# A change to a kernel

A Trainium2 kernel in raw Bass. Each change is traced through the code before it is run; then its result is given, and at the end why.

## The inputs

From the reference program:

~~~python
kernel_name = 'mk_decoder_postln_d2_seqx_r8_69ca25'
~~~

The reference program's inputs, by name, type and shape:

~~~text
x: float32 [4, 256, 256]
ctx_512: float32 [4, 256, 64]
L0_attn_w_q: float32 [256, 2048]
L0_attn_b_q: float32 [2048]
L0_attn_w_k: float32 [256, 2048]
L0_attn_b_k: float32 [2048]
L0_attn_w_v: float32 [256, 2048]
L0_attn_b_v: float32 [2048]
L0_attn_w_o: float32 [2048, 256]
L0_attn_b_o: float32 [256]
L0_xattn_Wq: float32 [64, 64]
L0_xattn_Wk: float32 [64, 64]
L0_xattn_gamma_raw: float32 []
L0_ffn_weight: float32 [256, 256]
L0_ffn_scale: float32 [256]
L0_ffn_expert_masks: float32 [32, 256, 256]
L0_ffn_router_w: float32 [32, 256]
L1_attn_Wq: float32 [256, 2048]
L1_attn_Wk: float32 [256, 512]
L1_attn_Wv: float32 [256, 512]
L1_attn_Wo: float32 [2048, 256]
L1_attn_head_scale: float32 [1, 16, 1, 1]
L1_xattn_W_k: float32 [64, 64]
L1_xattn_b_k: float32 [64]
L1_xattn_ln_gamma: float32 [256]
L1_xattn_ln_beta: float32 [256]
L1_ffn_w_router: float32 [256, 16]
L1_ffn_we1: float32 [16, 256, 128]
L1_ffn_we3: float32 [16, 256, 128]
L1_ffn_we2: float32 [16, 128, 256]
L1_ffn_ws1: float32 [256, 512]
L1_ffn_ws3: float32 [256, 512]
L1_ffn_ws2: float32 [512, 256]
~~~

## The kernel

This version passes the check below. Parts that the changes do not touch are left out, as marked.

~~~python
import concourse.bass as bass
from concourse import mybir
from contextlib import ExitStack
F32 = mybir.dt.float32
F32R = mybir.dt.float32r
BF16 = mybir.dt.bfloat16
ALU = mybir.AluOpType
ACT = mybir.ActivationFunctionType
AX = mybir.AxisListType
P = 128
B, T, D = 4, 256, 256
NT = B * T // P
# ... lines 13 to 15 left out
BANK = 512
# ... lines 17 to 19 left out
PASS_STEPS, STEPS = HEADS // 2, GROUP // 2
PAIRS_OF_HEADS = 2 * PASS_STEPS
SCALE = DH ** -0.5
DC = 64
EPS = 1e-5
EXPERTS0 = 32
# ... lines 26 to 29 left out
HALF_TILES = (range(0, NT // 2), range(NT // 2, NT))
# ... lines 31 to 62 left out
        sb = lambda name, shape, dt=F32: ctx.enter_context(nc.sbuf_tensor(name, shape, dt))
# ... lines 64 to 69 left out
        c.sim = sb("sim", [P, NT, T])
# ... lines 71 to 81 left out
        c.small = sb("small", [P, 2, KC * D])
# ... lines 83 to 93 left out
        c.raw = {n: sb(f"raw_{n}", [DH, GROUP, D] if n == "o" else [P, KC, GROUP * DH]) for n in "qkvo"}
        c.spare = sb("spare", [P, 4, 2 * BANK])
        c.masks = Masks(c)
        c.grouping = Grouping(c, sb)
# ... lines 98 to 108 left out
LOW = slice(DC, 2 * DC)
# ... lines 110 to 114 left out
def keep_warm(c, count, bank=3):
# ... lines 116 to 118 left out
class Beginning:
    def __init__(self, c):
        self.c, self.nc, self.a = c, c.nc, c.a
    def __enter__(self):
        c = self.c
        self.memory = ExitStack()
        sb = lambda name, shape, dt=F32: self.memory.enter_context(c.nc.sbuf_tensor(f"su_{name}", shape, dt))
# ... lines 126 to 132 left out
        S = lambda name: c.sem(f"su_{name}")
        self.s_x = [S(f"x{h}") for h in range(2)]
# ... lines 135 to 169 left out
    def load_x(self, sp, h):
        sp.dma_start(self.c.x[:, 4 * h:4 * h + 4], self.a["x"][2 * h:2 * h + 2].rearrange("b (t p) d -> p (b t) d", p=P)).then_inc(self.s_x[h], 16)
    def turn_x(self, pe, h):
        c = self.c
        pe.wait_ge(self.s_x[h], 16)
# ... lines 175 to 245 left out
    def high(self, act):
# ... lines 247 to 254 left out
        small = c.banks[2][:, 0:3 * DC].rearrange("k (i n) -> k i n", i=3)
        nc.scalar.activation(self.wt[:, :, 0], small, ACT.Copy)
        nc.scalar.activation(self.wt[:, :, 1], small, ACT.Copy)
        nc.scalar.activation(c.rt[:, :, :, 0], again(c.banks[2][:, 256:256 + KC * EXPERTS0].rearrange("p (k e) -> p k e", k=KC), EXPERTS0), ACT.Copy).then_inc(self.s_small_hi, 1)
# ... lines 259 to 266 left out
        for b in range(B):
            act.wait_ge(self.s_scores, b + 1)
            src = c.banks[1 + b][:].rearrange("p (h n) -> p h n", h=2)
            nc.scalar.activation(c.sim[:, 2 * b:2 * b + 2], src, ACT.Copy, scale=1.0 / 16).then_inc(self.s_sim, 1)
# ... lines 271 to 276 left out
    def low_x(self, dve, h):
        for k in range(KC):
            dve.wait_ge(self.s_x_hi, KC * h + k + 1)
            self.nc.vector.tensor_tensor(self.c.xt_lo[:, k, self.half(h)], self.c.banks[3 + k][:], f32(self.c.xt_hi[:, k, self.half(h)]), ALU.subtract).then_inc(self.s_x_lo, 1)
# ... lines 281 to 294 left out
    def low_others(self, dve):
        c, nc = self.c, self.nc
        for h in range(2):
            dve.wait_ge(self.s_ctx_hi, h + 1)
            nc.vector.tensor_tensor(self.ctxt_lo[:, self.half(h)], c.banks[h][:], f32(self.ctxt_hi[:, self.half(h)]), ALU.subtract).then_inc(self.s_ctx_lo, 1)
        dve.wait_ge(self.s_small_hi, 1)
        small = c.banks[2][LOW, 0:3 * DC].rearrange("k (i n) -> k i n", i=3)
        nc.vector.tensor_tensor(self.wt[LOW, :, 0], small, f32(self.wt[LOW, :, 0]), ALU.subtract)
        nc.vector.tensor_tensor(self.wt[LOW, :, 1], small, f32(self.wt[LOW, :, 1]), ALU.subtract)
        nc.vector.tensor_tensor(c.rt[:, :, :, 1], again(c.banks[2][:, 256:256 + KC * EXPERTS0].rearrange("p (k e) -> p k e", k=KC), EXPERTS0),
                                f32(c.rt[:, :, :, 0]), ALU.subtract).then_inc(self.s_small_lo, 1)
        self.low_x(dve, 1)
    def low_products(self, dve):
# ... lines 308 to 317 left out
        for h in range(2):
            dve.wait_ge(self.s_rows, h + 1)
            nc.vector.tensor_tensor(c.kv[:, 4 * h:4 * h + 4], c.banks[4 - 4 * h][:].rearrange("p (t n) -> p t n", t=4),
                                    c.rows[:, ROW_BK, 0:P].unsqueeze(1).broadcast_to([P, 4, P]), ALU.add).then_inc(self.s_kv, 1)
    def gamma(self, dve):
# ... lines 323 to 329 left out
        nc.vector.tensor_scalar(c.quarter[:], c.gamma[:], 0.25, None, ALU.mult).then_inc(self.s_ready, 1)
# ... lines 331 to 336 left out
class AttentionWeights:
    def __init__(self, c, layer):
        self.c, self.layer, self.rope = c, layer, layer == 1
# ... lines 340 to 344 left out
    def __enter__(self):
        self.memory = ExitStack()
        sb = lambda name, shape, dt=F32: self.memory.enter_context(self.c.nc.sbuf_tensor(f"a{self.layer}_{name}", shape, dt))
        S = lambda name: self.c.sem(f"a{self.layer}_{name}")
        shape = {n: [P, KC, self.width[n]] for n in "qkv"} | {"o": [DH, GROUP, D]}
        self.raw = {n: self.c.raw[n][:] if n == "o" else self.c.raw[n][:, :, 0:self.width[n]] for n in "qkvo"}
# ... lines 351 to 370 left out
    def units(self, s):
        if self.rope:
            first, ahead = s % PASS_STEPS == 0, s % STEPS and (s + 1) % PASS_STEPS
# ... lines 374 to 378 left out
        if self.rope and n in "qk":
            return (self.s_raw_odd if g % 2 else self.s_raw)[n], (g // 2 + 1) * 16
        return self.s_raw[n], (g + 1) * 16
    def gather(self, pool, half):
        for i in range(STAGES):
            pool.wait_ge(self.s_stored[i], 16 * stored(i, half))
        for t in HALF_TILES[half]:
            place = self.c.grouping.place[:, t:t + 1]
            self.c.nc.gpsimd.indirect_dma_start(self.got[t], None, self.c.y_sorted[half], bass.IndirectOffsetOnAxis(place, 0)).then_inc(self.s_got[t], 16)
# ... lines 388 to 398 left out
    def root(self, pool, half):
# ... lines 400 to 403 left out
        nc.gpsimd.tensor_tensor(norm.rstd[:, part], norm.shifted[:, part], self.c.half_neg[:, part], ALU.pow).then_inc(norm.s_rstd, 1)
# ... lines 405 to 408 left out
    def first_loads(self, sp, which="kqvo"):
# ... lines 410 to 416 left out
    def split(self, pool, parts, done):
        nc = self.c.nc
        for hi, lo, raw in parts:
            n = self.own.inc(nc.gpsimd.tensor_tensor(hi, raw, self.c.one[:].unsqueeze(1).broadcast_to(list(raw.shape)), ALU.mult))
        pool.wait_ge(self.own.sem, n)
        for hi, lo, raw in parts:
            last = nc.gpsimd.tensor_tensor(lo, raw, f32(hi), ALU.subtract)
        last.then_inc(done, 1)
# ... lines 425 to 442 left out
    def second_splits(self, pool):
        self.split_all(pool, "v", 0, self.s_split_v)
class Masks:
    PAIRS, RAW = EXPERTS0 // 2, 2
    def __init__(self, c):
        self.c, self.nc = c, c.nc
# ... lines 449 to 458 stand in the diff
        if pair == 0:
            sp.wait_ge(self.s_spare, 1)
        elif pair >= self.RAW:
            sp.wait_ge(self.s_masked, pair - self.RAW + 1)
        for e in range(2):
            sp.dma_start(self.raw[pair % self.RAW][:, e], self.c.a["L0_ffn_expert_masks"][2 * pair + e].rearrange("(k p) i -> p k i", p=P)).then_inc(self.s_raw[pair % self.RAW], 16)
    def mask(self, pool, pair):
        pool.wait_ge(self.s_raw[pair % self.RAW], (pair // self.RAW + 1) * 32)
        wide = self.c.tern[:].unsqueeze(1).broadcast_to([P, 2, KC, D])
        self.nc.gpsimd.tensor_tensor(self.masked[pair], self.raw[pair % self.RAW], wide, ALU.mult).then_inc(self.s_masked, 1)
NORM_STEP, TURN_STEP = 4, 5
KEEP_STEP, KEPT_STEP, FIRST_NORM_STEP, X_STEP, FLAT_STEP, LOGITS_STEP, RANK_STEP = 6, 8, 9, 10, 11, 12, 13
# ... lines 471 to 485 left out
        if not rope and s in EARLY:
# ... lines 487 to 498 left out
def attention(c, layer, weights, beginning=None):
    nc, a = c.nc, c.a
    rope = layer == 1
    KH, units = weights.KH, weights.units
    s_raw, s_split_proj, s_split_v, s_split_o = weights.s_raw, weights.s_split_proj, weights.s_split_v, weights.s_split_o
    LAST = PAIRS_OF_HEADS - 1
# ... lines 505 to 521 left out
    with ExitStack() as ctx:
        sb = lambda name, shape, dt=F32: ctx.enter_context(nc.sbuf_tensor(f"a{layer}_{name}", shape, dt))
# ... lines 524 to 539 left out
        S = lambda name: c.sem(f"a{layer}_{name}")
# ... lines 541 to 548 left out
        if not rope:
            s_tanh, s_kept, s_kept_t, s_residual = S("tanh"), S("kept"), S("kept_t"), S("residual")
# ... lines 551 to 562 left out
        def _(sp):
# ... lines 564 to 570 left out
            for g in range(1, LAST_GROUP + 1):
# ... lines 572 to 586 left out
                if not rope and g == 1:
                    sp.dma_start(grouping.numbers[:], a["numbers"][:, 0:HALF_NT]).then_inc(grouping.s_numbers, 16)
# ... lines 589 to 592 left out
        def _(pool):
# ... lines 594 to 611 left out
            def ternary():
                pool.wait_ge(c.s_ffn_weight, 16)
                nc.gpsimd.tensor_scalar(c.clipped[:], c.ffn_weight[:], 2.0, 1.0, ALU.mult, ALU.min)
                pool.drain()
                nc.gpsimd.tensor_scalar(c.ffn_weight[:], c.clipped[:], -1.0, 12582912.0, ALU.max, ALU.add)
                pool.drain()
                nc.gpsimd.tensor_scalar(c.tern[:], c.ffn_weight[:], -12582912.0, None, ALU.add)
# ... lines 619 to 630 stand in the diff
            whole = c.one[:].broadcast_to([P, NTOK])
            values = c.kv[:].rearrange("p t n -> p (t n)")
            weighted = values
            def split_keys(part):
                if part == 0:
                    nc.gpsimd.tensor_tensor(c.kv_hi[:].rearrange("p t n -> p (t n)"), values, whole, ALU.mult)
                    nc.gpsimd.tensor_scalar(c.kvt_mean[:], c.kvt_sum[:], -1.0 / T, None, ALU.mult)
# ... lines 638 to 647 left out
                elif part == 3:
# ... lines 649 to 651 left out
                    nc.gpsimd.tensor_tensor(c.kvg_lo[:], weighted, f32(c.kvg_hi[:]), ALU.subtract).then_inc(c.masks.s_spare, 1)
# ... lines 653 to 660 left out
                weights.gather(pool, 1)
            for s in range(LAST + 1):
                if not rope and s % STEPS:
# ... lines 664 to 678 stand in the diff
                    split_o(s // STEPS)
                if s % STEPS == 0 and s < LAST - 1 and not rope:
                    split_v(s // STEPS + 1)
                if not rope and s == 0:
                    pool.wait_ge(c.s_rows, 4 * 16)
                    nc.gpsimd.tensor_tensor(c.x[:], c.x[:], c.rows[:, ROW_BO].unsqueeze(1).broadcast_to([P, NT, D]), ALU.add).then_inc(s_residual, 1)
                if rope and s == NORM_STEP - 1:
                    weights.root(pool, 1)
                if not rope and s % STEPS and s // STEPS < 4:
                    split_keys(s // STEPS)
                if not rope:
# ... lines 690 to 695 stand in the diff
                n = number[step, s, u]
                if n >= RING:
                    pe.wait_ge(s_taken, n - RING + 1)
# ... lines 699 to 797 left out
            def last_output(heads):
                pe.wait_ge(s_split_o, LAST_GROUP + 1)
                pe.wait_ge(s_taken, taken("pv", LAST - 1 + (heads.stop - 1) // 2, (heads.stop - 1) % 2))
                for u in range(2):
                    pe.wait_ge(s_exp, LAST * NT + B + 2 * u)
# ... lines 803 to 818 left out
            def kept_transposes(half):
                pe.wait_ge(s_kept, half + 1)
                if half:
                    pe.wait_ge(s_taken, taken("pv", LAST, 1))
# ... lines 823 to 859 left out
            for s in range(LAST + 1):
# ... lines 861 to 869 left out
                first = 1 if rope and count else 2
# ... lines 871 to 978 left out
        def _(dve):
# ... lines 980 to 1005 left out
            def peaks(s):
                for i in range(3):
# ... lines 1008 to 1010 left out
                    mask = c.causal[:, 2 - width // P:].rearrange("p m k -> p (m k)")
# ... lines 1012 to 1020 left out
            def pv(s):
                for j in range(2):
# ... lines 1023 to 1029 left out
                    nc.vector.scalar_tensor_tensor(ot_lo[:, at], ring_bank("pv", s, j)[:], factor, f32(ot_hi[:, at]), op,
                                                   ALU.subtract).then_inc(s_taken, 1)
            def turn():
                for k in range(KC):
                    dve.wait_ge(weights.s_turn_hi, k + 1)
                    nc.vector.tensor_tensor(c.xt_lo[:, k, HALF:], ring_bank("turn", 0, k)[:], f32(c.xt_hi[:, k, HALF:]), ALU.subtract).then_inc(s_taken, 1)
# ... lines 1036 to 1041 left out
            def threshold(tile, begin, end):
                if rope or tile >= NT:
                    return
                if begin == 0:
                    nc.vector.tensor_copy(work[0][:], c.sim[:, tile])
                for op in range(begin, end):
# ... lines 1048 to 1050 left out
                        nc.vector.max(top8[:], work[r % 2][:])
                    elif r < ROUNDS - 1:
                        nc.vector.match_replace(work[1 - r % 2][:], top8[:], work[r % 2][:], -3e38)
# ... lines 1054 to 1060 stand in the diff
            def search(ops):
                for op in range(searched[0], searched[0] + ops):
                    threshold(SEARCHED[op // (2 * ROUNDS)], op % (2 * ROUNDS), op % (2 * ROUNDS) + 1)
                searched[0] += ops
            def middle(half):
                dve.wait_ge(s_tanh, half + 1)
                nc.vector.tensor_scalar(doubled[half], doubled[half], 1.0, c.quarter[:], ALU.add, ALU.mult)
            def keep(half, tiles):
# ... lines 1069 to 1072 left out
                if tiles.stop == HALF_TILES[half].stop:
                    last.then_inc(s_kept, 1)
            def symmetric(half):
                for u in range(B // 2):
                    b = 2 * half + u
                    dve.wait_ge(s_kept_t, b + 1)
                    rows = c.sim[:, 2 * b:2 * b + 2].rearrange("p t n -> p (t n)")
                    bank = c.banks[4 + b] if half else ring_bank("kept", 0, u)
                    last = nc.vector.tensor_tensor(rows, rows, bank[:], ALU.add)
# ... lines 1082 to 1098 stand in the diff
                    grouping.norm1.moments(dve, lambda t: c.x[:, t], 0)
                elif s == X_STEP:
                    for k in range(KC):
                        dve.wait_ge(s_early_hi, k + 1)
                        nc.vector.tensor_tensor(c.xt_lo[:, k, 0:HALF], ring_bank("turn", 0, k)[:], f32(c.xt_hi[:, k, 0:HALF]), ALU.subtract).then_inc(s_taken, 1)
                elif s == FLAT_STEP:
                    dve.wait_ge(grouping.s_flat, 1)
                    nc.vector.memset(grouping.total[:], 0.0).then_inc(s_taken, 1)
# ... lines 1107 to 1138 left out
            for s in range(LAST + 1):
# ... lines 1140 to 1152 left out
                if not late:
# ... lines 1154 to 1167 left out
                    if s < LAST - 1 and not (rope and count):
# ... lines 1169 to 1171 left out
                if late:
                    for u in range(1, count):
                        if u == 2:
                            inverses(s + 1)
# ... lines 1176 to 1181 stand in the diff
                    if not rope and s == 1:
                        dve.wait_ge(s_residual, 1)
                if s % STEPS and s < LAST:
# ... lines 1185 to 1189 left out
                            search(BETWEEN)
                        output(s // STEPS, u, ring_bank("o", s // STEPS, u))
                if rope and s % STEPS and s < NORM_STEP:
# ... lines 1193 to 1200 stand in the diff
                output(LAST_GROUP, u, c.banks[u])
class Norm:
    def __init__(self, c, name, sb, summed=False):
# ... lines 1204 to 1207 left out
        self.stats, self.mv = sb(f"{name}_stats", [P, NT, 6]), sb(f"{name}_mv", [P, NT, 2])
        self.shifted, self.rstd = sb(f"{name}_shifted", [P, NT]), sb(f"{name}_rstd", [P, NT])
# ... lines 1210 to 1219 left out
    def means(self, pool):
        for half in range(2):
            part = slice(HALF_TILES[half].start, HALF_TILES[half].stop)
            pool.wait_ge(self.s_sum, half + 1)
            self.nc.gpsimd.tensor_scalar(self.neg_mean[:, part], self.sums[:, part], -1.0 / D, None, ALU.mult).then_inc(self.s_mean, 1)
# ... lines 1225 to 1245 left out
    def apply(self, dve, half, s_done):
        self.wait(dve, half)
        for t in HALF_TILES[half]:
            x = self.c.x[:, t]
            mean, op = (self.neg_mean[:, t:t + 1], ALU.add) if self.summed else (self.mv[:, t, 0:1], ALU.subtract)
            self.nc.vector.tensor_scalar(x, x, mean, self.rstd[:, t:t + 1], op, ALU.mult).then_inc(s_done, 1)
class Transposed:
# ... lines 1253 to 1266 left out
    def dve(self, dve, halves=range(2)):
        for n, h, k in self.order(halves):
            dve.wait_ge(self.s_hi, self.base + n + 1)
            cols = slice(h * HALF, (h + 1) * HALF)
            self.nc.vector.tensor_tensor(self.c.xt_lo[:, k, cols], self.c.banks[4 + n][:], f32(self.c.xt_hi[:, k, cols]), ALU.subtract).then_inc(self.s_lo, 1)
    def wait(self, pe, half=1):
# ... lines 1273 to 1275 left out
class Router:
    def __init__(self, c, name, sb, w, experts, raw_banks, out, flat=None):
        self.c, self.nc, self.w, self.experts, self.raw_banks, self.out = c, c.nc, w, experts, raw_banks, out
        self.flat = flat if flat is not None else sb(f"{name}_flat", [2 * experts, NTOK])[:]
        self.s_raw, self.s_flat, self.s_logits = (c.sem(f"{name}_{n}") for n in ("raw", "flat", "logits"))
# ... lines 1281 to 1284 left out
        for half, bank in enumerate(self.raw_banks):
# ... lines 1286 to 1299 left out
    def act(self, act):
        for half, bank in enumerate(self.raw_banks):
            act.wait_ge(self.s_raw, half + 1)
            self.nc.scalar.activation(self.flat[:, half * HALF:(half + 1) * HALF], bank[0:2 * self.experts], ACT.Copy).then_inc(self.s_flat, 1)
SLOTS0 = 64
TILES0 = 39
CHUNK = BANK // SLOTS0
HALF_CHUNKS = -(-TILES0 // CHUNK)
CHUNKS = 2 * HALF_CHUNKS
HALF_NT = NT // 2
# ... lines 1310 to 1315 left out
class Grouping:
    def __init__(self, c, sb):
        self.c, self.nc = c, c.nc
        self.norm1, self.norm2 = (Norm(c, f"b_norm{i}", sb) for i in (1, 2))
        self.place, self.gain = sb("place", [P, NT], mybir.dt.uint32), sb("gain", [P, NT])
        self.numbers, self.chosen = sb("numbers", [P, HALF_NT, EXPERTS0]), sb("chosen", [P, HALF_NT + 1, EXPERTS0], BF16)
# ... lines 1322 to 1339 stand in the diff
        row = self.c.sim[0:1, HALF_NT * h:HALF_NT * h + 3].rearrange("p t n -> p (t n)").bitcast(BF16)
        return row[:, 0:TILES0 * EXPERTS0].rearrange("p (j e) -> p j e", e=EXPERTS0)
    def turn(self, pe, h, k, bank, done):
        pe.wait_ge(self.s_x, HALF_NT * (h + 1))
        for t in range(HALF_NT):
            last = self.nc.tensor.transpose(bank[:, t * P:(t + 1) * P], self.c.x[:, HALF_NT * h + t, k * P:(k + 1) * P], self.c.ident[:])
        last.then_inc(done, 1)
    def raw(self, pe, h, bank):
# ... lines 1348 to 1353 left out
    def logits(self, pe, h, bank):
# ... lines 1355 to 1359 left out
    def rank(self, pe, h, bank):
        pe.wait_ge(self.s_chosen, h + 1)
        out = bank[:, 0:(HALF_NT + 1) * EXPERTS0]
        self.nc.tensor.matmul(out, self.earlier[:], self.chosen[:].rearrange("p t e -> p (t e)"), start=True, stop=False)
        for t in range(HALF_NT):
            later = HALF_NT - t
            last = self.nc.tensor.matmul(out[:, (t + 1) * EXPERTS0:], self.every[:], self.chosen[:, t:t + 1].broadcast_to([P, later, EXPERTS0]),
                                         start=False, stop=t == HALF_NT - 1)
        last.then_inc(self.s_rank, 1)
    def flatten(self, act, h, bank):
# ... lines 1370 to 1378 stand in the diff
        for t in HALF_TILES[h]:
            where = bass.IndirectOffsetOnAxis(self.place[:, t:t + 1], 0)
            self.nc.gpsimd.indirect_dma_start(self.c.sorted_rows[h], where, self.c.x[:, t], None).then_inc(self.s_scattered[h], 16)
    def constants(self, dve):
        nc = self.nc
        nc.vector.memset(self.chosen[:, HALF_NT], 0.0)
        nc.vector.memset(self.every[:], 1.0)
        nc.vector.memset(self.ones[:], 1.0)
        nc.vector.memset(self.magic[:, 0:1], MAGIC)
        nc.vector.memset(self.magic[:, 1:2], -MAGIC)
        nc.vector.memset(self.tile_expert[:, TILES0:], 0.0)
        nc.vector.tensor_scalar(self.earlier[:], self.c.causal[:, 1], 0.0, None, ALU.is_lt)
        dve.wait_ge(self.s_numbers, 16)
        nc.vector.tensor_copy(self.tile_number[:, 0:EXPERTS0], self.numbers[0:1, 0])
        nc.vector.tensor_scalar(self.tile_number[:, EXPERTS0:], self.numbers[0:1, 0, 0:TILES0 + 1 - EXPERTS0], float(EXPERTS0), None, ALU.add)
        dve.drain()
        nc.vector.tensor_scalar(self.numbers[:], self.numbers[:], -float(EXPERTS0), None, ALU.add)
    def first_norm(self, dve, h, tiles):
        c = self.c
        self.norm1.wait(dve, h)
        for t in tiles:
            self.nc.vector.scalar_tensor_tensor(c.x[:, t], c.x[:, t], self.norm1.rstd[:, t:t + 1], c.sim[:, t], ALU.mult, ALU.add)
    def second_moments(self, dve, h):
        dve.drain()
        self.norm2.moments(dve, lambda t: self.c.x[:, t], h)
    def second_norm(self, dve, h, tiles):
        c, norm2 = self.c, self.norm2
        norm2.wait(dve, h)
        for t in tiles:
            self.nc.vector.scalar_tensor_tensor(c.x[:, t], c.x[:, t], norm2.mv[:, t, 0:1], norm2.rstd[:, t:t + 1].broadcast_to([P, D]), ALU.subtract, ALU.mult).then_inc(self.s_x, 1)
    def wide(self, v):
# ... lines 1410 to 1454 stand in the diff
        self.nc.vector.reciprocal(self.gain[:, HALF_NT * h:HALF_NT * (h + 1)], self.total[:])
    def compare(self, dve, h):
        nc = self.nc
        dve.drain()
        nc.vector.tensor_tensor(self.hits(h), self.through[0:1].unsqueeze(1).broadcast_to([1, TILES0, EXPERTS0]),
                                self.tile_number[:, 0:TILES0].unsqueeze(2).broadcast_to([1, TILES0, EXPERTS0]), ALU.is_le)
    def find(self, dve, h):
        nc = self.nc
        dve.drain()
        nc.vector.tensor_reduce(self.tile_expert[:, 0:TILES0], self.hits(h), AX.X, ALU.add)
        dve.drain()
        nc.vector.tensor_scalar(self.tile_expert[:, 0:TILES0], self.tile_expert[:, 0:TILES0], float(EXPERTS0 - 1), float(D), ALU.min, ALU.mult)
        dve.drain()
        nc.vector.tensor_copy(self.column[h][:], self.tile_expert[:]).then_inc(self.s_column, 1)
def graph_and_masked_experts(c, weights):
    nc, a = c.nc, c.a
    PAIRS = EXPERTS0 // 2
    YBANKS, YSTEPS, SIDE = 3, CHUNKS * CHUNK // 2, c.banks[3]
    grouping = c.grouping
    with ExitStack() as ctx:
        sb = lambda name, shape, dt=F32: ctx.enter_context(nc.sbuf_tensor(f"b_{name}", shape, dt))
# ... lines 1476 to 1480 left out
        masked, s_masked = c.masks.masked, c.masks.s_masked
        w = sb("w", [P, KC, EXPERTS0, D], F32R)
        w_flat = w[:].rearrange("p k e d -> p (k e d)")
        homes = [c.kvt[:], flat_of(c.kv[:])] + [c.spare[:, i] for i in range(4)]
# ... lines 1485 to 1488 left out
        S = lambda name: c.sem(f"b_{name}")
# ... lines 1490 to 1505 left out
        def _(sp):
            def store(r):
# ... lines 1508 to 1510 left out
                first = half * HALF_CHUNKS * CHUNK
                rows = slice((tiles.start - first) * SLOTS0, (tiles.stop - first) * SLOTS0)
                sp.dma_start(c.y_sorted[half][rows].rearrange("(u p) d -> p u d", p=SLOTS0),
                             staged[r % STAGES][:, 0:len(tiles) * D].rearrange("p (u d) -> p u d", d=D)).then_inc(s_stored[r % STAGES], 16)
            def load(q):
                if q in TAKEN_FROM:
                    sp.wait_ge(s_xt, XT + KC * (TAKEN_FROM[q] + 1))
                sp.dma_start(sorted_x[q], c.sorted_rows[q // HALF_CHUNKS][q % HALF_CHUNKS * BANK:(q % HALF_CHUNKS + 1) * BANK].rearrange("(t p) d -> p t d", p=P)).then_inc(s_sorted[load_of[q % HALF_CHUNKS]], 16)
            sp.wait_ge(c.s_added, c.added)
            for sem in c.finished:
                sp.sem_clear(sem)
            sp.wait_ge(s_masked, PAIRS)
            sp.wait_ge(grouping.s_scattered[0], 16 * HALF_NT)
            for q in range(0, 2):
                load(q)
            sp.wait_ge(s_turned, 8)
            for q in range(2, HALF_CHUNKS):
                load(q)
            sp.wait_ge(s_turned, PAIRS)
# ... lines 1530 to 1532 left out
            sp.wait_ge(grouping.s_scattered[1], 16 * HALF_NT)
# ... lines 1534 to 1547 left out
        def _(pool):
            grouping.norm1.root(pool, 1, factor=c.less_sq[:])
            grouping.norm2.root(pool, 1)
# ... lines 1551 to 1558 stand in the diff
            def turn(pair):
                pe.wait_ge(s_masked, pair + 1)
                if pair >= 2:
                    pe.wait_ge(s_w, pair - 1)
                bank = c.banks[pair % 2][:].bitcast(BF16)
# ... lines 1564 to 1578 left out
            def products(q):
                pe.wait_ge(s_xt_lo, XT + KC * (q + 1))
                half, first_tile = q // HALF_CHUNKS, q % HALF_CHUNKS * CHUNK
# ... lines 1582 to 1589 stand in the diff
                    if j % 2 == 0 and m >= YBANKS:
                        pe.wait_ge(s_y, m - YBANKS + 1)
                    out = c.banks[m % YBANKS][0:SLOTS0, j % 2 * D:(j % 2 + 1) * D]
                    at = chunk_cols(q).start + j * SLOTS0
                    for k in range(KC):
                        moving = w_flat[:, bass.ds(columns[j] + k * EXPERTS0 * D, D)]
                        nc.tensor.matmul(out, c.xt_hi[:, k, at:at + SLOTS0], moving, start=k == 0, stop=False)
# ... lines 1597 to 1607 left out
            grouping.raw(pe, 1, SIDE)
            for pair in range(14, PAIRS):
                turn(pair)
            grouping.logits(pe, 1, SIDE)
            pe.wait_ge(grouping.s_column, 1)
            pe.wait_ge(s_w, PAIRS)
            turn_chunk(0)
# ... lines 1615 to 1620 stand in the diff
            turned3.wait(pe, 0)
        @block.scalar
        def _(act):
            def copied(pair):
                act.wait_ge(s_turned, pair + 1)
                nc.scalar.activation(w[:, :, 2 * pair:2 * pair + 2], c.banks[pair % 2][:].bitcast(BF16).rearrange("p (k e d) -> p k e d", k=KC, e=2), ACT.Copy).then_inc(s_w, 1)
            def high(q):
                if q >= 2:
                    act.wait_ge(s_out, CHUNK // 2 * (q - 1))
# ... lines 1630 to 1632 left out
            def evict(m):
# ... lines 1634 to 1638 left out
                nc.scalar.activation(staged[r % STAGES][:, part:part + width], c.banks[m % YBANKS][0:SLOTS0, 0:width], ACT.Copy).then_inc(s_y, 1)
# ... lines 1640 to 1659 left out
        def _(dve):
            def low(q):
                for k, bank in enumerate(chunk_banks(q)):
                    dve.wait_ge(s_xt_hi, XT + KC * q + k + 1)
# ... lines 1664 to 1673 stand in the diff
                nc.vector.tensor_tensor(c.xt_lo[:, k, HALF:], c.banks[6 + k][:], f32(c.xt_hi[:, k, HALF:]), ALU.subtract).then_inc(s_xt_lo, 1)
            grouping.choose(dve, 1, SIDE, s_done)
            low(0)
            low(1)
            grouping.put(dve, 1, SIDE, s_done)
# ... lines 1679 to 1690 left out
def cross_and_experts(c):
# ... lines 1692 to 1696 left out
    with ExitStack() as ctx:
        sb = lambda name, shape, dt=F32: ctx.enter_context(nc.sbuf_tensor(f"d_{name}", shape, dt))
# ... lines 1699 to 1706 left out
        logits = sb("logits", [P, NT, EXPERTS1])
        best, others, more = sb("best", [P, NT, 8]), sb("others", [P, NT, EXPERTS1]), sb("more", [P, NT, EXPERTS1])
        above, likely = sb("above", [P, NT, EXPERTS1]), sb("likely", [P, NT, EXPERTS1])
        total, weight = sb("total", [P, NT]), sb("weight", [P, NT])
        gate, primed = sb("gate", [P, NT, PIECES]), sb("primed", [P, 1])
        raw = [sb(f"raw{i}", [P, 3, D]) for i in range(2)]
# ... lines 1713 to 1715 left out
        S = lambda name: c.sem(f"d_{name}")
# ... lines 1717 to 1728 left out
        def _(sp):
            sp.wait_ge(c.s_added, c.added)
            sp.dma_start(wr[:], a["L1_ffn_w_router"].rearrange("(k p) e -> p k e", p=P)).then_inc(s_wr, 16)
            def load(j, done, first, third, second):
                sp.wait_ge(s_split_up, done)
                sp.dma_start(raw[j][:, 0].rearrange("p (k n) -> p k n", k=KC), first).then_inc(s_raw_up[j], 16)
                sp.dma_start(raw[j][:, 1].rearrange("p (k n) -> p k n", k=KC), third).then_inc(s_raw_up[j], 16)
                sp.wait_ge(s_split_down, done)
                sp.dma_start(raw[j][:, 2], second).then_inc(s_raw_down[j], 16)
# ... lines 1738 to 1750 left out
        def _(pool):
# ... lines 1752 to 1759 left out
            def split(j, part, done):
# ... lines 1761 to 1763 left out
                nc.gpsimd.tensor_tensor(w_lo[j][:, part], raw[j][:, part], f32(w_hi[j][:, part]), ALU.subtract).then_inc(done, 1)
# ... lines 1765 to 1772 left out
            def low(i, j):
                for half in range(2):
                    pool.wait_ge(s_h_hi, i * 4 + (2 * j + half + 1))
                    cols = slice(half * HALF, (half + 1) * HALF)
                    nc.gpsimd.tensor_tensor(h_lo[j][:, cols], act_full[j][:, cols], f32(h_hi[j][:, cols]), ALU.subtract).then_inc(s_h_lo, 1)
# ... lines 1778 to 1858 left out
        def _(act):
# ... lines 1860 to 1877 left out
            nc.scalar.activation(likely[:], above[:], ACT.Exp).then_inc(s_likely, 1)
# ... lines 1879 to 1892 left out
        def _(dve):
# ... lines 1894 to 1899 left out
            nc.vector.tensor_tensor(wr_split[:, :, :, 1], again(wr[:], EXPERTS1), f32(wr_split[:, :, :, 0]), ALU.subtract).then_inc(s_wr_lo, 1)
# ... lines 1901 to 1903 left out
            for h in range(2):
                dve.wait_ge(s_ot_hi, h + 1)
                cols = slice(h * HALF, (h + 1) * HALF)
                nc.vector.tensor_tensor(ot[LOW, cols], c.banks[h][LOW], f32(ot[LOW, cols]), ALU.subtract).then_inc(s_ot_lo, 1)
            for half in range(2):
# ... lines 1909 to 1917 left out
                nc.vector.tensor_scalar(peak[:, part], peak[:, part], -1.0, None, ALU.mult).then_inc(s_peak, 1)
            for half in range(2):
                part = slice(HALF_TILES[half].start, HALF_TILES[half].stop)
                dve.wait_ge(s_exp, HALF_TILES[half].stop)
# ... lines 1922 to 1930 left out
            wide = lambda v: v.broadcast_to([P, NT, EXPERTS1])
# ... lines 1932 to 1937 left out
            nc.vector.tensor_tensor(above[:], logits[:], wide(best[:, :, 0:1]), ALU.subtract).then_inc(s_above, 1)
# ... lines 1939 to 1957 left out
            flat = gate[:].rearrange("p t e -> p (t e)")
            def hidden(i, j):
                for half in range(2):
# ... lines 1961 to 1963 left out
                    nc.vector.tensor_tensor(act_full[j][:, cols], silu[:, half], c.banks[2 * half + 1][:], ALU.mult).then_inc(s_h, 1)
# ... lines 1965 to 1992 left out
def constants():
    import numpy as np
    freq = (1.0 / np.float32(10000.0) ** (np.arange(0, DH, 2, dtype=np.float32) / np.float32(DH))).astype(np.float32)
    angle = np.arange(T, dtype=np.float32)[None, :] * freq[:, None]
    cos, sin = np.cos(angle).astype(np.float32), np.sin(angle).astype(np.float32)
    return {
        "ident": np.eye(P, dtype=np.float32),
        "causal": np.triu(np.full((P, P), -1e30, np.float32), 1),
        "numbers": np.tile(np.arange(EXPERTS0, dtype=np.float32), (P, NT, 1)),
        "cos": np.concatenate([cos, cos]),
        "sin": np.concatenate([sin, -sin]),
    }
# ... lines 2005 to 2020 left out
~~~

## The check

Each version is built for the chip and then run in the instruction-level simulator with its race detector on. The run must end, and the outputs must be finite and agree with the reference within bounds. A version can fail by a data race, a semaphore race, a deadlock, NaN or inf, wrong values, a read of memory that it has not written, or a refusal by the build. The simulator fills memory that was never written with NaN and refuses most reads of bytes that still belong to an earlier tile.

## Change 1, to the kernel above

~~~diff
--- before.py
+++ after.py
@@ -449,10 +449,10 @@
         as_pair = lambda ap: ap.rearrange("p (e k d) -> p e k d", e=2, k=KC)
         flat = lambda ap: ap.rearrange("p k n -> p (k n)")
         self.raw = [as_pair(flat(c.kv[:])), as_pair(c.kvt[:])]
-        homes = [flat(home).bitcast(BF16) for home in (c.spare[:], c.small[:], c.raw["v"][:], c.raw["o"][:], c.raw["q"][:])]
+        homes = [flat(home).bitcast(BF16) for home in (c.spare[:], c.small[:], c.raw["v"][:], c.raw["q"][:], c.raw["o"][:])]
         size = 2 * KC * D
         self.masked = [as_pair(home[:, at:at + size]) for home in homes for at in range(0, home.shape[-1], size)]
-        self.AFTER_VALUES, self.AFTER_OUTPUT = 10, 12
+        self.AFTER_VALUES, self.AFTER_QUERIES, self.AFTER_OUTPUT = 10, 12, 14
         self.s_raw = [c.sem(f"mask_raw{i}") for i in range(self.RAW)]
         self.s_spare, self.s_masked = c.sem("mask_spare"), c.sem("masked")
     def load(self, sp, pair):
@@ -619,12 +619,13 @@
                 nc.gpsimd.memset(c.minus_two[:], -2.0)
                 pool.drain()
                 nc.gpsimd.tensor_tensor(c.less_sq[:], c.one_less[:], c.minus_two[:], ALU.pow)
-            MASKED_AT = {10: (0, 1), 12: (2, 3), 13: (4, 5), 14: range(6, c.masks.AFTER_OUTPUT), LAST: range(c.masks.AFTER_OUTPUT, c.masks.PAIRS)}
+            MASKED_AT = {10: (0, 1), 12: (2, 3), 13: (4, 5), 14: range(6, c.masks.AFTER_QUERIES), LAST: range(c.masks.AFTER_OUTPUT, c.masks.PAIRS)}
             def masks(s):
                 for pair in MASKED_AT.get(s, ()):
                     if pair == 0:
                         pool.wait_ge(s_kept, 1)
                     if pair == c.masks.AFTER_OUTPUT:
+                        pool.wait_ge(s_kept, 2)
                         pool.drain()
                     c.masks.mask(pool, pair)
             batches = lambda ap: ap[:].rearrange("p (b t) -> p b t", b=B)
@@ -664,15 +665,17 @@
                     split_o(s // STEPS)
                 if rope and s % STEPS == 0 and s + 2 <= LAST:
                     rotate(s + 2)
-                if not rope and s == KEPT_STEP - 1:
+                if not rope and s == KEEP_STEP - 1:
                     ternary()
                     pool.drain()
                 if not rope and s == FIRST_NORM_STEP:
                     grouping.norm1.root(pool, 0, factor=c.less_sq[:])
+                    grouping.early_first_norm(pool)
                 if s + 3 <= LAST:
                     split_proj(s + 3)
                 if not rope and s == FIRST_NORM_STEP:
                     grouping.norm2.root(pool, 0)
+                    grouping.early_second_norm(pool)
                 if rope and s % STEPS and s + 2 <= LAST:
                     rotate(s + 2)
                 if rope and s % STEPS == 0:
@@ -690,6 +693,9 @@
                     masks(s)
                 if not rope and s == RANK_STEP + 1:
                     grouping.scatter(pool, 0)
+                    pool.drain()
+                    for pair in range(c.masks.AFTER_QUERIES, c.masks.AFTER_OUTPUT):
+                        c.masks.mask(pool, pair)
         @block.tensor
         def _(pe):
             def claim(step, s, u):
@@ -1054,7 +1060,7 @@
                     else:
                         nc.vector.tensor_copy(c.thr[:, tile:tile + 1], top8[:, (KEEP - 1) % 8:(KEEP - 1) % 8 + 1])
             PART, BETWEEN = 2 * ROUNDS // STEPS, 4
-            OPS = {KEEP_STEP: 5, KEPT_STEP: 2, FIRST_NORM_STEP: 0, X_STEP: 2, FLAT_STEP: 3, LOGITS_STEP: 2, RANK_STEP: 0, LAST - 1: 0, LAST: 0}
+            OPS = {KEEP_STEP: 5, KEPT_STEP: 2, FIRST_NORM_STEP: 2, X_STEP: 2, FLAT_STEP: 3, LOGITS_STEP: 0, RANK_STEP: 0, LAST - 1: 0, LAST: 0}
             FIRST_SEARCHED = NT // 2 - 1
             SEARCHED = [t for t in range(NT) if t != FIRST_SEARCHED]
             searched = [0]
@@ -1082,17 +1088,13 @@
                     if not half:
                         last.then_inc(s_taken, 1)
             def beside(s, u):
-                pair = range(2 * u, 2 * u + 2)
                 if s == KEEP_STEP and u == 0:
                     middle(0)
                 elif s == KEEP_STEP and u < 3:
                     keep(0, range(2 * u - 2, 2 * u))
-                elif s == FIRST_NORM_STEP and u < 2:
-                    grouping.first_norm(dve, 0, pair)
-                elif s == FIRST_NORM_STEP and u == 2:
+                elif s == FIRST_NORM_STEP and u == 0:
+                    dve.wait_ge(grouping.s_first, 1)
                     grouping.second_moments(dve, 0)
-                elif s == X_STEP and u < 2:
-                    grouping.second_norm(dve, 0, pair)
             def early(s):
                 if s == KEPT_STEP:
                     symmetric(0)
@@ -1176,6 +1178,11 @@
                         proj(s + 2, u)
                 if s == LAST - 1 or s < LAST and late and count < 3:
                     inverses(s + 1)
+                if not rope and s == LAST - 1:
+                    grouping.compare(dve, 0)
+                    grouping.find(dve, 0)
+                if not rope and s == KEEP_STEP - 2:
+                    grouping.constants(dve)
                 if rope and s == PASS_STEPS - 2:
                     for u in range(NT // 2):
                         values(1, u)
@@ -1193,8 +1200,6 @@
                     weights.sums(dve, range(NT // 2 + s - 1, NT // 2 + s + 1))
                 if rope and s == TURN_STEP:
                     turn()
-                if not rope and s == KEEP_STEP - 1:
-                    grouping.constants(dve)
             if not rope:
                 symmetric(1)
             for u in range(2):
@@ -1322,18 +1327,18 @@
         self.earlier, self.every = sb("earlier", [P, P], BF16), sb("every", [P, P], BF16)
         self.segments, self.through, self.ones = sb("segments", [P, EXPERTS0]), sb("through", [P, EXPERTS0]), sb("ones", [P, EXPERTS0])
         self.magic = sb("magic", [P, 2])
-        self.top, self.first, self.total, self.place_f = (sb(n, [P, HALF_NT]) for n in ("top", "first", "total", "place_f"))
+        self.top, self.first, self.total = (sb(n, [P, HALF_NT]) for n in ("top", "first", "total"))
         self.tile_number, self.tile_expert = sb("tile_number", [1, TILES0 + 1]), sb("tile_expert", [1, TILES0 + 1])
         self.column = [sb(f"column{h}", [1, TILES0 + 1], mybir.dt.int32) for h in range(2)]
         S = lambda name: c.sem(f"b_{name}")
         self.s_numbers, self.s_x, self.s_raw, self.s_flat, self.s_logits = S("numbers"), S("x"), S("raw"), S("flat"), S("logits")
         self.s_above, self.s_likely, self.s_chosen, self.s_rank, self.s_place, self.s_column = (S(n) for n in ("above", "likely", "chosen", "rank", "place", "column"))
         self.s_scattered = [S(f"scattered{h}") for h in range(2)]
+        self.s_first = S("first")
     def scratch(self, h):
-        tile = lambda i: self.c.sim[:, HALF_NT * h + i]
-        grid = lambda ap: ap.rearrange("p (t e) -> p t e", e=EXPERTS0)
+        tile = self.c.sim[:, HALF_NT * h + 2]
         size = HALF_NT * EXPERTS0
-        return grid(tile(2)[:, 0:size]), grid(tile(2)[:, size:2 * size]), grid(tile(3)[:, 0:size]), tile(0)[:, 0:size + EXPERTS0]
+        return [tile[:, i * size:(i + 1) * size].rearrange("p (t e) -> p t e", e=EXPERTS0) for i in range(2)]
     def flat(self, h):
         return self.c.sim[0:2 * EXPERTS0, HALF_NT * h:HALF_NT * h + 2].rearrange("p t n -> p (t n)")
     def hits(self, h):
@@ -1370,9 +1375,21 @@
         act.wait_ge(self.s_raw, h + 1)
         self.nc.scalar.activation(self.flat(h), bank[0:2 * EXPERTS0], ACT.Copy).then_inc(self.s_flat, 1)
     def exp(self, act, h):
-        found, above, likely, ranks = self.scratch(h)
+        above, likely = self.scratch(h)
         act.wait_ge(self.s_chosen, h + 1)
         self.nc.scalar.activation(likely, above, ACT.Exp).then_inc(self.s_likely, 1)
+    def early_first_norm(self, pool):
+        c = self.c
+        pool.drain()
+        for t in HALF_TILES[0]:
+            self.nc.gpsimd.tensor_scalar(c.x[:, t], c.x[:, t], self.norm1.rstd[:, t:t + 1], None, ALU.mult)
+        pool.drain()
+        self.nc.gpsimd.tensor_tensor(c.x[:, 0:HALF_NT], c.x[:, 0:HALF_NT], c.sim[:, 0:HALF_NT], ALU.add).then_inc(self.s_first, 1)
+    def early_second_norm(self, pool):
+        c, norm2 = self.c, self.norm2
+        pool.drain()
+        for t in HALF_TILES[0]:
+            self.nc.gpsimd.tensor_scalar(c.x[:, t], c.x[:, t], norm2.mv[:, t, 0:1], norm2.rstd[:, t:t + 1], ALU.subtract, ALU.mult).then_inc(self.s_x, 1)
     def scatter(self, pool, h):
         pool.wait_ge(self.c.s_blank[h], 16)
         pool.wait_ge(self.s_place, h + 1)
@@ -1410,45 +1427,49 @@
         return v[:].unsqueeze(2).broadcast_to([P, HALF_NT, EXPERTS0])
     def choose(self, dve, h, bank, done):
         nc = self.nc
-        found, above, likely, ranks = self.scratch(h)
+        above, likely = self.scratch(h)
         dve.wait_ge(self.s_logits, h + 1)
         logits = bank[:, 0:HALF_NT * EXPERTS0].rearrange("p (t e) -> p t e", t=HALF_NT)
         nc.vector.tensor_reduce(self.top[:], logits, AX.X, ALU.max)
         dve.drain()
-        nc.vector.tensor_tensor(above, logits, self.wide(self.top), ALU.subtract).then_inc(done, 1)
-        dve.drain()
-        nc.vector.scalar_tensor_tensor(found, above, 0.0, self.numbers[:], ALU.is_ge, ALU.mult)
-        dve.drain()
-        nc.vector.tensor_reduce(self.first[:], found, AX.X, ALU.min)
-        dve.drain()
-        nc.vector.tensor_tensor(self.chosen[:, 0:HALF_NT], found, self.wide(self.first), ALU.is_equal).then_inc(self.s_chosen, 1)
+        nc.vector.tensor_tensor(logits, logits, self.wide(self.top), ALU.subtract)
+        dve.drain()
+        nc.vector.tensor_copy(above, logits)
+        nc.vector.scalar_tensor_tensor(logits, logits, 0.0, self.numbers[:], ALU.is_ge, ALU.mult)
+        dve.drain()
+        nc.vector.tensor_reduce(self.first[:], logits, AX.X, ALU.min)
+        dve.drain()
+        nc.vector.tensor_tensor(self.chosen[:, 0:HALF_NT], logits, self.wide(self.first), ALU.is_equal).then_inc(self.s_chosen, 1)
+        dve.drain()
+        nc.vector.memset(self.total[:], 0.0).then_inc(done, 1)
     def put(self, dve, h, bank, done):
         nc = self.nc
-        found, above, likely, ranks = self.scratch(h)
+        size = HALF_NT * EXPERTS0
+        ranks = bank[:, 0:size].rearrange("p (t e) -> p t e", t=HALF_NT)
+        counts, places = bank[:, size:size + EXPERTS0], bank[:, size:size + HALF_NT]
         segments, through = self.segments, self.through
         dve.wait_ge(self.s_rank, h + 1)
-        nc.vector.tensor_copy(ranks, bank[:, 0:(HALF_NT + 1) * EXPERTS0]).then_inc(done, 1)
-        dve.drain()
-        size = HALF_NT * EXPERTS0
-        nc.vector.tensor_scalar(segments[:], ranks[:, size:], 1.0 / SLOTS0, 0.5 - 0.5 / SLOTS0, ALU.mult, ALU.add)
+        nc.vector.tensor_scalar(counts, counts, 1.0 / SLOTS0, 0.5 - 0.5 / SLOTS0, ALU.mult, ALU.add)
         for i in range(2):
             dve.drain()
-            nc.vector.tensor_tensor(segments[:], segments[:], self.magic[:, i:i + 1].broadcast_to([P, EXPERTS0]), ALU.add)
-        dve.drain()
-        nc.vector.tensor_tensor_scan(through[:], self.ones[:], segments[:], 0.0, ALU.mult, ALU.add)
-        dve.drain()
-        nc.vector.tensor_tensor(segments[:], through[:], segments[:], ALU.subtract)
+            nc.vector.tensor_tensor(counts, counts, self.magic[:, i:i + 1].broadcast_to([P, EXPERTS0]), ALU.add)
+        dve.drain()
+        nc.vector.tensor_tensor_scan(through[:], self.ones[:], counts, 0.0, ALU.mult, ALU.add)
+        dve.drain()
+        nc.vector.tensor_tensor(segments[:], through[:], counts, ALU.subtract)
         dve.drain()
         wide_row = segments[:].unsqueeze(1).broadcast_to([P, HALF_NT, EXPERTS0])
-        nc.vector.scalar_tensor_tensor(found, wide_row, float(SLOTS0), ranks[:, 0:size].rearrange("p (t e) -> p t e", t=HALF_NT), ALU.mult, ALU.add)
-        dve.drain()
-        nc.vector.tensor_tensor(found, found, self.chosen[:, 0:HALF_NT], ALU.mult)
-        dve.drain()
-        nc.vector.tensor_reduce(self.place_f[:], found, AX.X, ALU.add)
-        dve.drain()
-        nc.vector.tensor_copy(self.place[:, HALF_NT * h:HALF_NT * (h + 1)], self.place_f[:]).then_inc(self.s_place, 1)
+        nc.vector.scalar_tensor_tensor(ranks, wide_row, float(SLOTS0), ranks, ALU.mult, ALU.add)
+        dve.drain()
+        nc.vector.tensor_tensor(ranks, ranks, self.chosen[:, 0:HALF_NT], ALU.mult)
+        dve.drain()
+        nc.vector.tensor_reduce(places, ranks, AX.X, ALU.add)
+        dve.drain()
+        nc.vector.tensor_copy(self.place[:, HALF_NT * h:HALF_NT * (h + 1)], places).then_inc(self.s_place, 1)
+        dve.drain()
+        nc.vector.memset(self.first[:], 0.0).then_inc(done, 1)
     def weigh(self, dve, h):
-        found, above, likely, ranks = self.scratch(h)
+        above, likely = self.scratch(h)
         dve.wait_ge(self.s_likely, h + 1)
         self.nc.vector.tensor_reduce(self.total[:], likely, AX.X, ALU.add)
         dve.drain()
@@ -1551,8 +1572,8 @@
             grouping.scatter(pool, 1)
             pool.wait_ge(s_turned, PAIRS)
             weights.first_splits(pool)
+            weights.second_splits(pool)
             weights.gather(pool, 0)
-            weights.second_splits(pool)
             weights.root(pool, 0)
         @block.tensor
         def _(pe):
@@ -1582,8 +1603,6 @@
                 _, columns = nc.values_load_multi_w_load_instructions(grouping.column[half][0:1, first_tile:first_tile + CHUNK], engines=[mybir.EngineType.PE], min_val=0, max_val=(EXPERTS0 - 1) * D,
                                                                       skip_runtime_bounds_check_because="VectorE counts at least 0 experts and takes at most the last")
                 for j in range(tiles_in(q)):
-                    if j == CHUNK // 2 and q == 0:
-                        grouping.rank(pe, 1, SIDE)
                     if j == CHUNK // 2 and q == CHUNKS - 1:
                         turned3.pe(pe, s_norm3, HALF_NT, range(1))
                     m = (q * CHUNK + j) // 2
@@ -1615,6 +1634,8 @@
             for q in range(CHUNKS):
                 if q + 1 < CHUNKS:
                     turn_chunk(q + 1)
+                if q == 0:
+                    grouping.rank(pe, 1, SIDE)
                 if q == HALF_CHUNKS:
                     pe.wait_ge(grouping.s_column, 2)
                 products(q)
@@ -1664,10 +1685,8 @@
                     nc.vector.tensor_tensor(c.xt_lo[:, k, chunk_cols(q)], bank[:], f32(c.xt_hi[:, k, chunk_cols(q)]), ALU.subtract).then_inc(s_xt_lo, 1)
             dve.drain()
             grouping.norm1.moments(dve, lambda t: c.x[:, t], 1)
-            grouping.compare(dve, 0)
             grouping.first_norm(dve, 1, HALF_TILES[1])
             grouping.second_moments(dve, 1)
-            grouping.find(dve, 0)
             grouping.second_norm(dve, 1, HALF_TILES[1])
             for k in range(KC):
                 dve.wait_ge(s_xt_hi, k + 1)
~~~

### Trace

1. Hunks in diff order.
 - `homes` swaps `raw["q"]` and `raw["o"]`; `AFTER_QUERIES` = 12, `AFTER_OUTPUT` = 14.
 - `MASKED_AT` is re-cut, and pair 14 gains a wait `s_kept >= 2`.
 - Pool: `ternary` goes from step 7 to step 5, both early norms go to Pool at step 9, and pairs 12 and 13 follow the scatter at step 14.
 - `OPS` is redistributed and `beside` loses the norm calls.
 - DVE: `compare(0)` and `find(0)` move to `LAST - 1`; `constants` moves from step 5 to step 4.
 - `Grouping` loses `place_f`, gains `s_first`, and `scratch` shrinks to `sim[:, 4h+2]`.
 - `choose` and `put` work in the PSUM bank.
 - Graph block: `second_splits` comes before `gather(0)`, `rank(1)` comes before `products(0)`, and DVE loses `compare(0)`/`find(0)`.

2. Mask homes. A masked pair takes 2*KC*D = 1024 BF16 columns. `spare` has 4096 fp32 = 8192 BF16, pairs 0..7; `small` has 1024 fp32, pairs 8 and 9. `raw["v"]` takes 10 and 11, as `AFTER_VALUES` confirms. The old constants 10 and 12 give each remaining home two pairs, so q takes 12 and 13, o takes 14 and 15. The total of 16 equals `PAIRS`, so no slot is missing.

3. Is raw q still being read when pair 12 is written? `LAST` is 15. `if s + 3 <= LAST: split_proj(s + 3)` last runs at s = 12. The write is at s = 14 on the same Pool queue, behind `pool.drain()`. For o, `split_o(7)` runs at s = 15 before `masks(15)`, which drains before pair 14. The sequence is 0..5 at steps 10, 12, 13; 6..11 in `masks(14)`; then 12, 13, 14, 15. Each pair is masked once, in the order `load` expects: pair 12 loads after `s_masked >= 11`, pair 14 after 13. The load calls in `_(sp)` are left out.

4. Can `s_kept >= 2` stay unmet at LAST? `keep` increments once per half, and `kept_transposes(1)` already needs 2. Pool's split work for step 15 precedes `masks(15)`, so no printed DVE step needs anything behind that wait. It closes on printed lines.

5. `ternary` at step 5 waits `s_ffn_weight >= 16`; its DMA line is left out. Its first consumer, `norm1.root` with `less_sq`, is at step 9, and the internal drains remain. `constants` at step 4 waits for `numbers`, which sp issues at g == 1. Its outputs are first used at the logits and rank steps.

6. Early first norm. Pool's `root(pool, 0, ...)` writes `norm1.rstd`; `early_first_norm` drains, multiplies x tiles 0..3 by rstd, drains, adds `sim[:, 0:4]` and increments `s_first`. Who finishes sim? DVE `symmetric(0)` at step 8, ahead of the norm1 moments on the same queue, and root consumes those moments' result. The body of `moments` is left out; its statistics must finish before aggregation, and that also covers the earlier sim writes. The algebra equals the old `x*rstd + sim`.

7. Does step 9 cycle? Pool's root needs the moments that DVE issues in its early part; DVE `beside(9, 0)` waits `s_first >= 1`; Pool supplies it, does `split_proj(12)`, then norm2 root needs `second_moments`, which DVE issues after `s_first`. Each link runs forward. `early_second_norm` comes after root, whose wait for the moments settles mv and their reads of x, and its drain settles rstd, before x is overwritten.

8. `s_x` now has increments from two engines. Pool gives 1..4, and PE `turn` for h = 0 waits 4. DVE's half-1 increments come in the later block, after DVE has waited `s_early_hi`, which follows from PE's turn. So 4 cannot be met by DVE increments, and 8 needs both sets.

9. `OPS` sums: old 5+2+0+2+3+2 = 14; new 5+2+2+2+3+0 = 14. The two operations move earlier, so the search total is unchanged and every threshold is still found.

10. `choose` in PSUM. Each instruction has one PSUM tensor input; the other is top, numbers or first in SBUF. Outputs to PSUM are fp32, a 4-byte dtype as the Trainium skill's PSUM page requires of VectorE. The copy to `above` reads logits before the in-place mask on the same DVE queue. `s_chosen` comes after two more drains, so ACT sees a complete `above`. `chosen` is the last reader of logits, hence PE `rank`, which waits for it, cannot overwrite live bank data. `done` still increments once per call.

11. `put`: ranks occupy columns 0..127, counts 128..159, places 128..131. Counts are scaled, rounded through fp32 by two additions, scanned, then subtracted into `segments`. Only later does the reduction write places, over dead counts. Drains separate every dependent pair. Rank's first matmul has start=True over all 160 columns, so DVE's earlier writes in the bank do not seed the sum. The trailing `memset(first)` touches a dead value before `done`.

12. Scratch overlap with `hits`: 39*32 = 1248 BF16 = 624 fp32, reaching tile 2 columns 0..111. `above` is columns 0..127, `likely` 128..255. Does `compare` overwrite `above` in partition 0 while ACT reads it in `exp`? `weigh` waits `s_likely`, and it closes this if it comes before `compare`. Its calls are left out for both halves. For h = 0, choose and put are steps earlier than `LAST - 1`. For h = 1, `low(0)` and `low(1)` stand between choose and put, and `low(1)` waits on ACT's later copies. `likely` itself is not overlapped. No printed line shows a race, yet this is the least covered access.

13. `compare(0)` at step 14 reads `through` from put at the rank step; put(1) rewrites it much later on the same engine. `tile_number` and the tail of `tile_expert` come from `constants`. `find(0)` increments `s_column` to 1, and PE still waits 1 and 2.

14. Graph block. PE issues `logits(1)`, turns chunks 0 and 1, then `rank(1)` waits `s_chosen >= 2`. DVE's `choose(1)` stands before low(0), so it needs nothing after rank. Put(1) follows low(1), whose transposes are already issued. No cycle appears.

15. `second_splits` before `gather(0)` needs raw v loaded. Those DMA lines are left out; gather(0) feeds PE `turned3` inside the last chunk, so only a v load behind the final stores would cycle. The printed `s_turned >= PAIRS` waits on both sp and Pool suggest loading at that point.

16. Forecast. No fault follows from the printed lines. The riskiest new access is Pool's read of sim in `early_first_norm`, closed by the moments-to-root wait behind `symmetric(0)`; next is the `hits`/`above` overlap, dependent on `weigh`'s place. A pass is expected.

Verdict before the run: it passes the check (chance of passing: 77 in 100).

### Result

The version failed with a semaphore race.

~~~text
SemaphoreRace: SP (I-4143) clears semaphore 183:a0_kept from 2 to 0 and is not ordered after Pool (I-476)'s wait for it >= 2, which this update can make false again: on hardware the wait may pass before that, after it, or never.
~~~

## Trying a fix

SP (I-4143) clears semaphore 183, `a0_kept`, from 2 to 0; Pool (I-476) is the new `pool.wait_ge(s_kept, 2)` before pair 14 at `LAST`. The clear is likely `sp.sem_clear(sem)` over `c.finished` in the graph block. `c.s_added` evidently does not imply that Pool passed this wait. PE's last `s_split_o` wait proves `split_o(7)`, which Pool issues before `masks(15)`, and so covers the older `s_kept >= 1` wait at step 10, but not the new one. If the clear lands first, Pool never sees 2. The repair must order the clear after Pool's wait. Pool's sixteenth `s_masked` increment follows that wait, and SP already waits for `PAIRS` right after clearing; moving that wait first supplies the order and keeps the new guard.

~~~diff
--- before.py
+++ after.py
@@ -1539,7 +1539,7 @@
                 sp.dma_start(sorted_x[q], c.sorted_rows[q // HALF_CHUNKS][q % HALF_CHUNKS * BANK:(q % HALF_CHUNKS + 1) * BANK].rearrange("(t p) d -> p t d", p=P)).then_inc(s_sorted[load_of[q % HALF_CHUNKS]], 16)
             sp.wait_ge(c.s_added, c.added)
+            sp.wait_ge(s_masked, PAIRS)
             for sem in c.finished:
                 sp.sem_clear(sem)
-            sp.wait_ge(s_masked, PAIRS)
             sp.wait_ge(grouping.s_scattered[0], 16 * HALF_NT)
             for q in range(0, 2):
~~~

Mask 15 follows the `s_kept` wait on Pool, so `s_masked >= 16` orders the clear behind it. No SP instruction that could signal stood between the clears and that wait, so nothing relied on clears before it. `s_masked` is probably outside `c.finished`, since its old wait came after the clears. The remaining risk is a second fault hidden so far: the `hits`/`above` overlap, or left-out loads behind the reordered `second_splits`. A pass is likelier than not. Chance of passing: 80 in 100.

The patched version passed the check.

The pass confirms that the patch cures the race, though the patched version was not run on a chip. Nothing of the change is given up: only the clears wait longer, because SP's `s_masked` wait already stood directly behind them. That `split_o(7)` covered the older wait by way of PE is partly a guess, since the value of `LAST_GROUP` and what feeds `c.s_added` are left out. What `c.finished` holds is left out too; that the reported clear comes from that loop is read from the message and from the pass.

## Why change 1 failed

A clear must be ordered after each wait that it can make false; the message states this rule. Before the change, the only printed Pool wait on `s_kept` stood at step 10, and later work that feeds `c.s_added` likely ordered it before the clear.

The Trainium skill's architecture overview says the engines run in parallel and synchronize only through semaphores, so a chip is exposed as well. If the clear came first, with both increments of `s_kept` already spent, Pool would likely wait for ever, and SP would then likely hang at 16. No run shows that hang (not run).

The trace in hindsight. Step 4 went wrong. It took up the new `pool.wait_ge(s_kept, 2)` and asked whether the wait could stay unmet, for lack of increments or through a cycle. It relied on "`keep` increments once per half" and assumed that a count once reached stays reached. It did not ask who lowers the semaphore.

The printed block could have raised the question: `for sem in c.finished: sp.sem_clear(sem)` stands before `sp.wait_ge(s_masked, PAIRS)`, the first printed SP wait there that covers pair 14. Setting these lines beside the new late wait shows that the printed code does not supply the order.

Steps 3, 5 and 15 looked at SP only for its loads. Step 16 carried the miss of step 4 into "No fault follows from the printed lines", and its forecast of a pass was wrong. It did not look at SP; it named the `sim` read and the `hits`/`above` overlap as the riskiest places, and the clears were never visited.

To carry over. When a change adds a wait on a semaphore that another engine later clears, check that the clear is ordered after that wait, for example by an increment which the waiting engine makes after the wait and which the clearing engine awaits, directly or by way of other engines. Enough increments alone do not make the wait safe.
